# Channel-gate PSUM bank assignment and PE/ACT ordering in the prologue of a fused conv-gate and attention kernel

A Trainium2 kernel in raw Bass, reviewed for correctness before it was run.

## The reference

~~~python
import numpy as np
import jax
import jax.numpy as jnp
def _softmax(x, axis=-1):
    return jax.nn.softmax(x, axis=axis)
def _gelu(x):
    return jax.nn.gelu(x, approximate=True)
def _silu(x):
    return jax.nn.silu(x)
def _sigmoid(x):
    return jax.nn.sigmoid(x)
def _layernorm(x, axis=-1, eps=1e-05):
    m = jnp.mean(x, axis=axis, keepdims=True)
    v = jnp.var(x, axis=axis, keepdims=True)
    return (x - m) / jnp.sqrt(v + eps)
def _scatter_add(tgt, idx, src, axis=0):
    return tgt.at[idx].add(src)
def _segment_sum(src, seg, n):
    return jax.ops.segment_sum(src, seg, n)
kernel_name = 'mk_conv_seq_d2_conv_nchw256_r4_ece2c6'
def setup_inputs(seed: int=0):
    np.random.seed(seed)
    _w = jnp.asarray
    def _rec_inputs():
        import jax
        import jax.numpy as jnp
        _gk = jax.random.key(seed)
        x = -0.000125 + 0.9999 * jax.random.normal(jax.random.fold_in(_gk, 1), (32, 64, 16, 16), jnp.float32)
        return x
    x = _rec_inputs()
    def _L0_conv_setup():
        import jax, jax.numpy as jnp
        from jax import lax
        import numpy as np
        key = jax.random.key(seed)
        k1, k2, k3 = jax.random.split(key, 3)
        B, C, H, W = (32, 64, 16, 16)
        KC, KS = (5, 5)
        x = jax.random.normal(k1, (B, C, H, W), dtype=jnp.float32)
        w_c = jax.random.normal(k2, (1, 1, KC), dtype=jnp.float32) * 0.3
        w_s = jax.random.normal(k3, (1, 2, KS, KS), dtype=jnp.float32) * 0.2
        return {'x': x, 'w_c': w_c, 'w_s': w_s}
    _L0_conv_all = _L0_conv_setup()
    _L0_conv_in = {k: v for k, v in _L0_conv_all.items() if k in ('w_c', 'w_s')}
    del _L0_conv_all
    def _L1_conv_setup():
        import math
        import jax, jax.numpy as jnp
        import numpy as np
        CHANNELS = 64
        NUM_HEADS = 4
        GROUPS = 32
        EPS = 1e-05
        key = jax.random.key(seed)
        ks = jax.random.split(key, 7)
        b, c, h, w = (8, CHANNELS, 48, 48)
        return {'x': jax.random.normal(ks[0], (b, c, h, w), dtype=jnp.float32), 'gn_w': jax.random.uniform(ks[1], (c,), dtype=jnp.float32), 'gn_b': jax.random.normal(ks[2], (c,), dtype=jnp.float32) * 0.02, 'qkv_w': jax.random.normal(ks[3], (3 * c, c), dtype=jnp.float32) * (1.0 / math.sqrt(c)), 'qkv_b': jax.random.normal(ks[4], (3 * c,), dtype=jnp.float32) * 0.02, 'proj_w': jax.random.normal(ks[5], (c, c), dtype=jnp.float32) * (1.0 / math.sqrt(c)), 'proj_b': jax.random.normal(ks[6], (c,), dtype=jnp.float32) * 0.02}
    _L1_conv_all = _L1_conv_setup()
    _L1_conv_in = {k: v for k, v in _L1_conv_all.items() if k in ('gn_w', 'gn_b', 'qkv_w', 'qkv_b', 'proj_w', 'proj_b')}
    del _L1_conv_all
    return {'x': x, 'L0_conv_w_c': _L0_conv_in['w_c'], 'L0_conv_w_s': _L0_conv_in['w_s'], 'L1_conv_gn_w': _L1_conv_in['gn_w'], 'L1_conv_gn_b': _L1_conv_in['gn_b'], 'L1_conv_qkv_w': _L1_conv_in['qkv_w'], 'L1_conv_qkv_b': _L1_conv_in['qkv_b'], 'L1_conv_proj_w': _L1_conv_in['proj_w'], 'L1_conv_proj_b': _L1_conv_in['proj_b']}
def reference(x, L0_conv_w_c, L0_conv_w_s, L1_conv_gn_w, L1_conv_gn_b, L1_conv_qkv_w, L1_conv_qkv_b, L1_conv_proj_w, L1_conv_proj_b):
    import jax
    import jax.numpy as jnp
    def _L0_conv_ref(x, w_c, w_s):
        import jax, jax.numpy as jnp
        from jax import lax
        import numpy as np
        y = jnp.mean(x, axis=(2, 3))
        y = lax.conv_general_dilated(y[:, None, :], w_c, (1,), 'SAME')[:, 0, :]
        yc = jax.nn.sigmoid(x * y[:, :, None, None])
        avg_out = jnp.mean(yc, axis=1, keepdims=True)
        max_out = jnp.max(yc, axis=1, keepdims=True)
        sa_in = jnp.concatenate([avg_out, max_out], axis=1)
        sa = jax.nn.sigmoid(lax.conv_general_dilated(sa_in, w_s, (1, 1), 'SAME'))
        return yc * sa + x
    def _L1_conv_ref(x, gn_w, gn_b, qkv_w, qkv_b, proj_w, proj_b):
        import math
        import jax, jax.numpy as jnp
        import numpy as np
        CHANNELS = 64
        NUM_HEADS = 4
        GROUPS = 32
        EPS = 1e-05
        b, c, h, w = x.shape
        nh = NUM_HEADS
        hd = c // nh
        hw = h * w
        xg = x.reshape(b, GROUPS, c // GROUPS, h, w)
        mean = jnp.mean(xg, axis=(2, 3, 4), keepdims=True)
        var = jnp.mean(jnp.square(xg - mean), axis=(2, 3, 4), keepdims=True)
        xn = (xg - mean) * jax.lax.rsqrt(var + EPS)
        xn = xn.reshape(b, c, h, w) * gn_w[None, :, None, None] + gn_b[None, :, None, None]
        qkv = jnp.einsum('bchw,oc->bohw', xn, qkv_w) + qkv_b[None, :, None, None]
        q, k, v = jnp.split(qkv, 3, axis=1)
        q = q.reshape(b, nh, hd, hw)
        k = k.reshape(b, nh, hd, hw)
        v = v.reshape(b, nh, hd, hw)
        scale = 1.0 / math.sqrt(hd)
        attn = jnp.einsum('bndi,bndj->bnij', q, k) * scale
        attn = jax.nn.softmax(attn, axis=-1)
        out = jnp.einsum('bnij,bndj->bndi', attn, v)
        out = out.reshape(b, c, h, w)
        out = jnp.einsum('bchw,oc->bohw', out, proj_w) + proj_b[None, :, None, None]
        return x + out
    def _gn(v, G=32, eps=1e-05):
        B_, C_, H_, W_ = v.shape
        g = v.reshape(B_, G, C_ // G, H_, W_)
        m = jnp.mean(g, axis=(2, 3, 4), keepdims=True)
        s = jnp.var(g, axis=(2, 3, 4), keepdims=True)
        return ((g - m) / jnp.sqrt(s + eps)).reshape(v.shape)
    def _ln_c(v, eps=1e-06):
        m = jnp.mean(v, axis=1, keepdims=True)
        s = jnp.var(v, axis=1, keepdims=True)
        return (v - m) / jnp.sqrt(s + eps)
    def _ln_t(v, eps=1e-05):
        m = jnp.mean(v, axis=-1, keepdims=True)
        s = jnp.var(v, axis=-1, keepdims=True)
        return (v - m) / jnp.sqrt(s + eps)
    def _to_tokens(v):
        B_, C_, H_, W_ = v.shape
        return v.reshape(B_, C_, H_ * W_).transpose(0, 2, 1)
    def _from_tokens(t, like):
        B_, C_, H_, W_ = like.shape
        return t.transpose(0, 2, 1).reshape(B_, C_, H_, W_)
    x = _L0_conv_ref(x, L0_conv_w_c, L0_conv_w_s)
    x = _L1_conv_ref(x, L1_conv_gn_w, L1_conv_gn_b, L1_conv_qkv_w, L1_conv_qkv_b, L1_conv_proj_w, L1_conv_proj_b)
    return x
_drawn_inputs = setup_inputs
def setup_inputs(seed=0):
    import zlib
    import numpy as np
    out = dict(_drawn_inputs(seed))
    spreads = {}
    factors = {'L0_conv_w_c': 6.445,
     'L0_conv_w_s': 15.909,
     'L1_conv_gn_b': 2.963,
     'L1_conv_qkv_b': 3.23,
     'L1_conv_proj_b': 2.797}
    for name, (base, spread) in spreads.items():
        noise = np.random.default_rng([zlib.crc32(name.encode()), seed]).standard_normal(out[name].shape)
        drawn = base * np.exp(spread * noise) if base else spread * noise
        out[name] = jnp.asarray(drawn.astype(out[name].dtype))
    for name, factor in factors.items():
        out[name] = (out[name] * factor).astype(out[name].dtype)
    return out
~~~

## The kernel before

This version failed with a data race:

~~~text
PsumBankConflict: PSUM bank conflict (core 0): PE WRITE(bank2) and the earlier Activation READ(bank2) both use PSUM bank 2, partitions 0-31, and nothing orders them: the earlier instruction is Activation instruction #7 and engine PE is only synchronized with Activation instructions through #6. Two engines may not access one 2048-byte PSUM bank within the same 32-partition quadrant at the same time, reads included and whether or not their bytes overlap (here partitions 0-127 on Activation and 0-127 on PE): the bank is one single-ported RAM per partition and the hardware does not arbitrate. On trn2 the NEFF runs to completion and NRT reports TRAINIUM_NC_ERROR_TYPE_PSUM_COLLISION (NRT_EXEC_COMPLETED_WITH_ERR, code 1004), a colliding read can return corrupted data and a colliding Activation or DVE write is mostly dropped; measured for every pairing of a PE write, an Activation read or write and a DVE read or write in one block, clean across quadrants and across banks. Order the two with a semaphore wait, or put them on different banks. (neuron-cc's scheduler fences such pairs, in a pass concourse does not run; Tile serializes the accesses to each PSUM bank.)
Prior Instruction I-682 : ACT Activation wait:S[yconv_ready]>=2 out=[dt.float32@yscale_set+4:[[16, 128], [1, 4]]] in=[dt.float32@bank2_set+4:[[512, 128], [1, 4]], 0, 0.00390625, 0] func=ActivationFunctionType.Copy  update:S[ys_ready]++1
[cut]
~~~

~~~python
from contextlib import ExitStack
import concourse.bass as bass
from concourse import mybir
F32 = mybir.dt.float32
BF16 = mybir.dt.bfloat16
ALU = mybir.AluOpType
ACT = mybir.ActivationFunctionType
AX = mybir.AxisListType
P = 128
IMAGES, C, SIDE = 32, 64, 16
N = SIDE * SIDE
PAIRS = IMAGES // 2
HEADS, HD = 4, 16
TILES = N // P
KS = 5
GROUP = 4
GROUPS = PAIRS // GROUP
SLOTS = 6
KQ = SLOTS * HD
UNITS = 2 * HEADS
RING = 4
EARLY = 2
EPS = 1e-5
LEAD = HEADS
SCALE = float(HD) ** -0.5
KPAD = SIDE * (SIDE + KS - 1)
C_DX, C_BAND = 0, KS * SIDE
C_IDENT = C_BAND + KS * P
C_MEAN = C_IDENT + P
C_GROUP = C_MEAN + 2
C_END = C_GROUP + P
TSTRIDE = KPAD + P
def program(nc, x, w_rows, vecs, w_all, select, consts, out):
    ctx = ExitStack()
    with ctx:
        def sb(name, shape, dt=F32):
            return ctx.enter_context(nc.sbuf_tensor(name, shape, dt))
        def sem(name):
            return ctx.enter_context(nc.semaphore(name))
        bank = [ctx.enter_context(nc.psum_tensor(f"bank{i}", [P, 512], F32)) for i in range(8)]
        parts_dram = nc.dram_tensor("parts_dram", [RING, 3, 2, HD, HEADS * 2 * N], BF16).ap()
        gate_dram = nc.dram_tensor("gate_dram", [IMAGES, N], F32).ap()
        xall = sb("xall", [P, PAIRS, N])
        ycall = sb("ycall", [P, PAIRS, N])
        gate = sb("gate", [P, PAIRS, N])
        con = sb("con", [P, C_END])
        wall = sb("wall", [P, 448])
        vec = sb("vec", [P, 5])
        wrow = sb("wrow", [P, KS + 2 * KS * KS])
        ident = con[:, C_IDENT:C_IDENT + P]
        groupavg = con[:, C_GROUP:C_GROUP + P]
        identb = sb("identb", [P, P], BF16)
        ysum = sb("ysum", [P, PAIRS])
        tapprod = sb("tapprod", [P, P * KS])
        band = sb("band", [P, P])
        yscale = sb("yscale", [P, PAIRS])
        bandprod = sb("bandprod", [P, 2 * KS * SIDE * KS])
        bandrow = sb("bandrow", [P, TILES, 2, KS * SIDE])
        toep = sb("toep", [P, 2 * TILES * TSTRIDE])
        junk = sb("junk", [P, 1])
        maps = sb("maps", [P, TILES, 2, IMAGES])
        gate_s = sb("gate_s", [2 * GROUP, GROUPS, N])
        sel = sb("sel", [2 * GROUP, EARLY * P])
        warm = sb("warm", [P, 512], BF16)
        pbias = sb("pbias", [P, 1])
        bn6 = sb("bn6", [P, 6])
        mv = sb("mv", [P, 2])
        gmv = sb("gmv", [P, 2])
        negvar = sb("negvar", [P, 1])
        vareps = sb("vareps", [P, 1])
        gna = sb("gna", [P, 1])
        gnb = sb("gnb", [P, 1])
        xn = sb("xn", [P, RING, N])
        z32 = sb("z32", [P, 2 * N])
        rest = sb("rest", [P, 2 * N])
        parts = sb("parts", [P, RING, 3, 2 * N], BF16)
        qs = sb("qs", [P, RING, HEADS, 2, N], BF16)
        ks = sb("ks", [P, RING, HEADS, 2, N], BF16)
        negmax = sb("negmax", [P, RING, HEADS, 2, TILES], BF16)
        maxrow = sb("maxrow", [16, RING, P], BF16)
        pt = sb("pt", [P, UNITS, TILES, N])
        vs = sb("vs", [P, RING, TILES, 2, HEADS, 2 * HD])
        rstd = sb("rstd", [P, 1])
        mhalf = sb("mhalf", [P, 1])
        o_tok = sb("otok", [P, 2 * N // 32, 32])
        orec = sb("orec", [P, 2 * N // 32])
        onorm = sb("onorm", [P, 2 * N])
        yo = sb("yo", [P, RING, N])
        b_qk, b_v, b_p, w_gn, b_gn = (vec[:, i:i + 1] for i in range(5))
        w_qk = [wall[:, a * P:(a + 1) * P] for a in range(2)]
        w_v = wall[:, 256:384]
        w_p = wall[:, 384:448]
        gate_bank = bank[3]
        s_bank = [bank[0], bank[1]]
        st_bank = [bank[2], bank[3]]
        o_bank = bank[4]
        z_bank = bank[5]
        v_psum = bank[6][:, 0:256]
        mt_psum = bank[6][0:16, 320:384].bitcast(BF16)
        y_psum = bank[7][:, 0:256]
        gs_psum = bank[7][:, 0:2]
        rows_in, con_in, ident_in, wall_in, vec_in, sel_in = sem("rows_in"), sem("con_in"), sem("ident_in"), sem("wall_in"), sem("vec_in"), sem("sel_in")
        x_in = [sem(f"x_in{g}") for g in range(GROUPS)]
        mhalf_ready = sem("mhalf_ready")
        identb_ready, fixed_ready = sem("identb_ready"), sem("fixed_ready")
        ysum_ready, yconv_ready, ys_ready = sem("ysum_ready"), sem("yconv_ready"), sem("ys_ready")
        yc_ready, yt_ready, maps_done = sem("yc_ready"), sem("yt_ready"), sem("maps_done")
        warm_ready, spread_ready = sem("warm_ready"), sem("spread_ready")
        prod_ready, band_ready, toep_zero, toep_in = sem("prod_ready"), sem("band_ready"), sem("toep_zero"), sem("toep_in")
        tapprod_ready, tap_ready, tables_ready = sem("tapprod_ready"), sem("tap_ready"), sem("tables_ready")
        sconv_ready, gate_ready = sem("sconv_ready"), sem("gate_ready")
        gate_out = [sem(f"gate_out{g}") for g in range(GROUPS)]
        gate_in = [sem(f"gate_in{g}") for g in range(GROUPS)]
        pb_ready, pbias_ready = sem("pb_ready"), sem("pbias_ready")
        u_ready, x1_ready = sem("u_ready"), sem("x1_ready")
        gn_stat, gn_var, gn_affine = sem("gn_stat"), sem("gn_var"), sem("gn_affine")
        gs_ready, xn_ready = sem("gs_ready"), sem("xn_ready")
        z_ready, v_ready = sem("z_ready"), sem("v_ready")
        p1_ready, z32_ready = sem("p1_ready"), sem("z32_ready")
        split_step = sem("split_step")
        parts_out, stack_in = sem("parts_out"), [sem(f"stack_in{r}") for r in range(RING)]
        s_ready, max_done = sem("s_ready"), sem("max_done")
        mt_ready, mrow_ready, mrow_in = sem("mt_ready"), sem("mrow_ready"), sem("mrow_in")
        st_ready, exp_done = sem("st_ready"), sem("exp_done")
        vs_ready, pv_done = sem("vs_ready"), sem("pv_done")
        norm_step, y_ready = sem("norm_step"), sem("y_ready")
        rstd_ready = sem("rstd_ready")
        yo_ready, out_ready = sem("yo_ready"), sem("out_ready")
        stored = sem("stored")
        def wait(eng, semaphore, value):
            if not isinstance(value, int) or value > 0:
                eng.wait_ge(semaphore, value)
        def at(t, p):
            return t[:, p, :] if isinstance(p, int) else t[:, bass.ds(p, 1), :].rearrange("p a n -> p (a n)")
        AHEAD, BEHIND = 5, 2
        LOOP_FROM, LOOP_TO = 2, 10
        def pipeline(eng, turn, before):
            def peeled(turns):
                for k in turns:
                    if k in before:
                        before[k]()
                    turn(k, lambda d, k=k: (k + d) % RING, lambda d, k=k: 0 <= k + d < PAIRS,
                         lambda d, k=k: (k + d) // RING + 1)
            peeled(range(-AHEAD, LOOP_FROM))
            with eng.Fori(0, (LOOP_TO - LOOP_FROM) // RING, 1) as laps:
                for j in range(LOOP_FROM, LOOP_FROM + RING):
                    turn(laps * RING + j, lambda d, j=j: (j + d) % RING, lambda d: True,
                         lambda d, j=j: laps + ((j + d) // RING + 1))
            peeled(range(LOOP_TO, PAIRS + BEHIND))
        block = ctx.enter_context(nc.Block())
        @block.sync
        def _(sp):
            sp.dma_start(wrow[:, :], w_rows.partition_broadcast(P)).then_inc(rows_in, 16)
            sp.dma_start(con[:, 0:C_IDENT], consts[:, 0:C_IDENT]).then_inc(con_in, 16)
            for g in range(GROUPS):
                sp.dma_start(xall[:, g * GROUP:(g + 1) * GROUP, :],
                             x[2 * g * GROUP:2 * (g + 1) * GROUP].rearrange("(g i) c n -> (i c) g n", i=2)).then_inc(x_in[g], 16)
                if g == 0:
                    sp.dma_start(sel[:, :], select).then_inc(sel_in, 16)
                    sp.dma_start(con[:, C_IDENT:C_END], consts[:, C_IDENT:C_END]).then_inc(ident_in, 16)
            sp.wait_ge(toep_zero, 1)
            sp.wait_ge(band_ready, 2)
            for y in range(SIDE // TILES):
                r = slice(SIDE * y, SIDE * (y + 1))
                dst = toep[r, :].rearrange("p (a c) -> p a c", c=TSTRIDE)[:, :, y * SIDE:(y + KS) * SIDE]
                sp.dma_start(dst, bandrow[r, :, :, :].rearrange("p t m n -> p (t m) n")).then_inc(toep_in, 16)
            sp.dma_start(wall[:, :], w_all).then_inc(wall_in, 16)
            sp.dma_start(vec[:, :], vecs).then_inc(vec_in, 16)
            def gate_write(g):
                sp.wait_ge(gate_ready, g + 1)
                sp.dma_start(gate_dram[2 * g * GROUP:2 * (g + 1) * GROUP, :], gate_s[:, g, :]).then_inc(gate_out[g], 16)
            def gate_read(g):
                sp.wait_ge(gate_out[g], 16)
                for a in range(2):
                    src = gate_dram[2 * g * GROUP:2 * (g + 1) * GROUP, :].rearrange("(q i) n -> i q n", i=2)[a]
                    sp.dma_start(gate[C * a:C * (a + 1), g * GROUP:(g + 1) * GROUP, :],
                                 src.unsqueeze(0).broadcast_to([C, GROUP, N])).then_inc(gate_in[g], 16)
            def before_1():
                gate_read(1)
                gate_write(2)
                gate_write(3)
            def before0():
                gate_read(2)
                gate_read(3)
            gate_write(0)
            gate_read(0)
            def turn(k, slot, has, lap):
                if has(0):
                    wait(sp, mrow_ready, k + 1)
                    sp.dma_start(qs[KQ:KQ + 1, slot(0), :, :, :].rearrange("p h a (t n) -> p (h a t) n", t=TILES),
                                 maxrow[:, slot(0), :]).then_inc(mrow_in, 16)
                if has(2):
                    r = slot(2)
                    wait(sp, parts_out, 16 * (k + 3))
                    for first, q_parts, k_part in ((0, 3, 0), (3, 2, 1), (5, 1, 2)):
                        rows = slice(first * HD, (first + q_parts) * HD)
                        src_q = parts_dram[r, 0:q_parts, 0, :, :].rearrange("s d n -> d s n")
                        src_k = parts_dram[r, k_part, 1, :, :].unsqueeze(1).broadcast_to([HD, q_parts, HEADS * 2 * N])
                        sp.dma_start(qs[rows, r, :, :, :].rearrange("p h a n -> p (h a n)"), src_q).then_inc(stack_in[r], 16)
                        sp.dma_start(ks[rows, r, :, :, :].rearrange("p h a n -> p (h a n)"), src_k).then_inc(stack_in[r], 16)
                if has(3):
                    r = slot(3)
                    wait(sp, split_step, 3 * (k + 4))
                    sp.dma_start(parts_dram[r].rearrange("s g d (h n) -> (g d h) s n", h=HEADS), parts[:, r, :, :]).then_inc(parts_out, 16)
                if has(-2):
                    wait(sp, out_ready, k - 1)
                    if isinstance(k, int):
                        dst = out[2 * (k - 2):2 * (k - 1)].rearrange("i c n -> (i c) n")
                    else:
                        dst = out[bass.ds(2 * (k - 2), 2)].rearrange("i c n -> (i c) n")
                    sp.dma_start(dst, at(xall, k - 2)).then_inc(stored, 16)
            pipeline(sp, turn, {-2: lambda: gate_write(1), -1: before_1, 0: before0})
            sp.wait_ge(stored, 16 * PAIRS)
        @block.gpsimd
        def _(pool):
            nc.gpsimd.memset(mhalf[:, :], -0.5).then_inc(mhalf_ready, 1)
            nc.gpsimd.memset(warm[:, :], 0.0).then_inc(warm_ready, 1)
            nc.gpsimd.memset(toep[:, :], 0.0).then_inc(toep_zero, 1)
            pool.wait_ge(mhalf_ready, 1)
            pool.wait_ge(rows_in, 16)
            pool.wait_ge(con_in, 16)
            nc.gpsimd.tensor_tensor(tapprod[:, :].rearrange("p (c d) -> p c d", d=KS),
                                    con[:, C_BAND:C_IDENT].rearrange("p (c d) -> p c d", d=KS),
                                    wrow[:, 0:KS].unsqueeze(1).broadcast_to([P, P, KS]), ALU.mult).then_inc(tapprod_ready, 1)
            nc.gpsimd.memset(vs[:, :, :, :, :, :].rearrange("p r t a h d -> p (r t a h) d")[:, :, HD:2 * HD], 1.0).then_inc(fixed_ready, 1)
            pool.wait_ge(fixed_ready, 1)
            nc.gpsimd.memset(ks[KQ:KQ + 1, :, :, :, :], 1.0).then_inc(fixed_ready, 1)
            pool.wait_ge(fixed_ready, 2)
            def turn(k, slot, has, lap):
                if has(5) and not (isinstance(k, int) and k + 5 < EARLY):
                    pool.wait_ge(x1_ready, EARLY)
                    for g in [(k + 5) // GROUP] if isinstance(k, int) else range(1, GROUPS):
                        pool.wait_ge(gate_in[g], 32)
                    nc.gpsimd.tensor_tensor(at(ycall, k + 5), at(ycall, k + 5), at(gate, k + 5), ALU.mult).then_inc(u_ready, 1)
                    pool.wait_ge(u_ready, k + 6)
                    nc.gpsimd.tensor_tensor(at(xall, k + 5), at(ycall, k + 5), at(xall, k + 5), ALU.add).then_inc(x1_ready, 1)
                on_pool = has(3) and not (isinstance(k, int) and k + 3 == 0)
                if on_pool:
                    r = slot(3)
                    wait(pool, p1_ready, k + 4)
                    wait(pool, z32_ready, k + 4)
                    wait(pool, split_step, 3 * (k + 3))
                    nc.gpsimd.tensor_tensor(rest[:, :], z32[:, :], parts[:, r, 0, :], ALU.subtract).then_inc(split_step, 1)
                    wait(pool, split_step, 3 * (k + 3) + 1)
                if has(4):
                    wait(pool, gn_var, 3 * (k + 5))
                    nc.gpsimd.tensor_tensor(rstd[:, :], vareps[:, :], mhalf[:, :], ALU.pow).then_inc(rstd_ready, 1)
                if on_pool:
                    nc.gpsimd.tensor_scalar(parts[:, r, 1, :], rest[:, :], 1.0, 0.0, ALU.mult, ALU.add).then_inc(split_step, 1)
                    wait(pool, split_step, 3 * (k + 3) + 2)
                    nc.gpsimd.tensor_tensor(parts[:, r, 2, :], rest[:, :], parts[:, r, 1, :], ALU.subtract).then_inc(split_step, 1)
                if has(-2):
                    wait(pool, yo_ready, k - 1)
                    nc.gpsimd.tensor_tensor(at(xall, k - 2), yo[:, slot(-2), :], at(xall, k - 2), ALU.add).then_inc(out_ready, 1)
            pipeline(pool, turn, {})
        @block.scalar
        def _(act):
            act.wait_ge(mhalf_ready, 1)
            nc.scalar.activation(junk[:, :], mhalf[:, :], ACT.Sigmoid).then_inc(tables_ready, 1)
            def channel_gate(g):
                act.wait_ge(yconv_ready, g + 1)
                nc.scalar.activation(yscale[:, g * GROUP:(g + 1) * GROUP], bank[2][:, g * GROUP:(g + 1) * GROUP],
                                     ACT.Copy, scale=1.0 / N).then_inc(ys_ready, 1)
                act.wait_ge(ys_ready, g + 1)
                for p in range(g * GROUP, (g + 1) * GROUP):
                    nc.scalar.activation(ycall[:, p, :], xall[:, p, :], ACT.Sigmoid,
                                         scale=yscale[:, p:p + 1]).then_inc(yc_ready, 1)
            def spatial_gate(g):
                act.wait_ge(sconv_ready, g + 1)
                nc.scalar.activation(gate_s[:, g, :], bank[4][0:2 * GROUP, 0:N], ACT.Sigmoid).then_inc(gate_ready, 1)
            channel_gate(0)
            channel_gate(1)
            spatial_gate(0)
            channel_gate(2)
            channel_gate(3)
            act.wait_ge(ident_in, 16)
            nc.scalar.copy(identb[:, :], ident).then_inc(identb_ready, 1)
            act.wait_ge(pbias_ready, 1)
            def before_2():
                for g in range(1, GROUPS):
                    spatial_gate(g)
                act.wait_ge(tables_ready, 1)
                nc.scalar.activation(junk[:, :], mhalf[:, :], ACT.Exp).then_inc(tables_ready, 1)
            def turn(k, slot, has, lap):
                for u in range(UNITS):
                    if has(-1 if u < LEAD else 0):
                        wait(act, st_ready, UNITS * k + u - LEAD + 1)
                        if u == 0:
                            wait(act, pv_done, 2 * (k - 1))
                        if u == LEAD:
                            wait(act, pv_done, 2 * k - 1)
                        nc.scalar.activation(pt[:, (u + LEAD) % UNITS, :, :].rearrange("p t n -> p (t n)"), st_bank[u % 2][:, :],
                                             ACT.Exp, scale=SCALE).then_inc(exp_done, 1)
                    if u == 0 and has(0):
                        wait(act, mt_ready, k + 1)
                        nc.scalar.copy(maxrow[:, slot(0), :], mt_psum).then_inc(mrow_ready, 1)
                    if u == 1 and has(3):
                        wait(act, z_ready, k + 4)
                        wait(act, parts_out, 16 * k)
                        nc.scalar.activation(parts[:, slot(3), 0, :], z_bank[:, :], ACT.Identity, bias=b_qk).then_inc(p1_ready, 1)
                    if u == 2 and has(3):
                        wait(act, split_step, 3 * (k + 2) + 1)
                        nc.scalar.activation(z32[:, :], z_bank[:, :], ACT.Identity, bias=b_qk).then_inc(z32_ready, 1)
                    if u == 5 and has(1):
                        wait(act, v_ready, k + 2)
                        nc.scalar.copy(vs[:, slot(1), :, :, :, :].rearrange("p t a h d -> p (t a h) d")[:, :, 0:HD],
                                       v_psum.rearrange("p (g d) -> p g d", d=HD)).then_inc(vs_ready, 1)
                    if u == 6 and has(-2):
                        wait(act, y_ready, k - 1)
                        if not has(3):
                            wait(act, out_ready, k - 5)
                        nc.scalar.activation(yo[:, slot(-2), :], y_psum, ACT.Identity, bias=pbias[:, 0:1]).then_inc(yo_ready, 1)
                    if u == 7 and has(4):
                        wait(act, gn_affine, 2 * (k + 5))
                        nc.scalar.activation(xn[:, slot(4), :], at(xall, k + 4), ACT.Identity, bias=gnb[:, 0:1], scale=gna[:, 0:1]).then_inc(xn_ready, 1)
            pipeline(act, turn, {-2: before_2})
        @block.vector
        def _(dve):
            dve.wait_ge(rows_in, 16)
            dve.wait_ge(con_in, 16)
            rows = 2 * KS
            dx_mask = con[:, C_DX:C_DX + SIDE * KS].rearrange("p (x d) -> p x d", d=KS).unsqueeze(1).broadcast_to([P, rows, SIDE, KS])
            dx_w = wrow[:, KS:KS + rows * KS].rearrange("p (r d) -> p r d", d=KS).unsqueeze(2).broadcast_to([P, rows, SIDE, KS])
            nc.vector.tensor_tensor(bandprod[:, :].rearrange("p (r x d) -> p r x d", r=rows, d=KS), dx_mask, dx_w,
                                    ALU.mult).then_inc(prod_ready, 1)
            dve.wait_ge(prod_ready, 1)
            nc.vector.tensor_reduce(bandrow[:, 0, :, :].rearrange("p m n -> p (m n)"),
                                    bandprod[:, :].rearrange("p (n d) -> p n d", d=KS), AX.X, ALU.add).then_inc(band_ready, 1)
            dve.wait_ge(band_ready, 1)
            nc.vector.tensor_copy(bandrow[:, 1, :, :], bandrow[:, 0, :, :]).then_inc(band_ready, 1)
            dve.wait_ge(tapprod_ready, 1)
            nc.vector.tensor_reduce(band[:, :], tapprod[:, :].rearrange("p (c d) -> p c d", d=KS), AX.X, ALU.add).then_inc(tap_ready, 1)
            def ysums(g):
                dve.wait_ge(x_in[g], 16)
                nc.vector.tensor_reduce(ysum[:, g * GROUP:(g + 1) * GROUP], xall[:, g * GROUP:(g + 1) * GROUP, :],
                                        AX.X, ALU.add).then_inc(ysum_ready, 1)
            def channel_maps(g):
                for p in range(g * GROUP, (g + 1) * GROUP):
                    dve.wait_ge(yt_ready, p + 1)
                    product = bank[p % 2][:, 0:2 * (P + 2)].rearrange("p (t n) -> p t n", t=TILES)
                    nc.vector.tensor_reduce(maps[:, :, 1, 2 * p:2 * p + 2],
                                            product[:, :, 0:P].rearrange("p t (i c) -> p t i c", c=C),
                                            AX.X, ALU.max).then_inc(maps_done, 1)
                    nc.vector.tensor_copy(maps[:, :, 0, 2 * p:2 * p + 2], product[:, :, P:P + 2]).then_inc(maps_done, 1)
            def early_x1(p):
                dve.wait_ge(spread_ready, p + 1)
                nc.vector.tensor_tensor(ycall[:, p, :], ycall[:, p, :], gate_bank[:, p * N:(p + 1) * N], ALU.mult).then_inc(u_ready, 1)
                dve.wait_ge(u_ready, p + 1)
                nc.vector.tensor_tensor(xall[:, p, :], ycall[:, p, :], xall[:, p, :], ALU.add).then_inc(x1_ready, 1)
            def before_3():
                channel_maps(1)
            def before_2():
                channel_maps(2)
                channel_maps(3)
            ysums(0)
            ysums(1)
            channel_maps(0)
            ysums(2)
            ysums(3)
            dve.wait_ge(pb_ready, 1)
            dve.wait_ge(vec_in, 16)
            nc.vector.tensor_tensor(pbias[:, :], bank[5][:, 0:1], b_p, ALU.add).then_inc(pbias_ready, 1)
            def turn(k, slot, has, lap):
                def gn_stats(i):
                    p = k + 5
                    if i == 0:
                        wait(dve, x1_ready, p + 1)
                        op = nc.vector.bn_stats(bn6[:, :], at(xall, p))
                    elif i == 1:
                        op = nc.vector.bn_aggr(mv[:, :], bn6[:, :])
                    else:
                        wait(dve, gn_stat, 3 * p + 2)
                        op = nc.vector.scalar_tensor_tensor(mv[:, 1:2], mv[:, 0:1], mv[:, 0:1], mv[:, 1:2], ALU.mult, ALU.add)
                    op.then_inc(gn_stat, 1)
                def gn_group(i):
                    p = k + 4
                    if i == 0:
                        wait(dve, gs_ready, p + 1)
                        wait(dve, gn_affine, 2 * p)
                        op = nc.vector.tensor_scalar(gmv[:, :], gs_psum, -1.0, None, ALU.mult)
                    else:
                        wait(dve, gn_var, 3 * p + i)
                        if i == 1:
                            op = nc.vector.scalar_tensor_tensor(negvar[:, :], gmv[:, 0:1], gmv[:, 0:1], gmv[:, 1:2], ALU.mult, ALU.add)
                        else:
                            op = nc.vector.tensor_scalar(vareps[:, :], negvar[:, :], -1.0, EPS, ALU.mult, ALU.add)
                    op.then_inc(gn_var, 1)
                def gn_scale(i):
                    if i == 0:
                        wait(dve, rstd_ready, k + 5)
                        wait(dve, xn_ready, k + 4)
                        nc.vector.tensor_tensor(gna[:, :], rstd[:, :], w_gn, ALU.mult).then_inc(gn_affine, 1)
                    else:
                        wait(dve, gn_affine, 2 * (k + 4) + 1)
                        nc.vector.scalar_tensor_tensor(gnb[:, :], gmv[:, 0:1], gna[:, 0:1], b_gn, ALU.mult, ALU.add).then_inc(gn_affine, 1)
                def norm(i, d):
                    if i == 0:
                        wait(dve, pv_done, 2 * (k + d + 1))
                        op = nc.vector.transpose(o_tok[:, :, :].rearrange("p b c -> p (b c)"), o_bank[:, :])
                    else:
                        wait(dve, norm_step, 4 * (k + d) + i)
                        if i == 1:
                            op = nc.vector.reciprocal(orec[:, :], o_tok[:, :, HD])
                        elif i == 2:
                            op = nc.vector.tensor_tensor(o_tok[:, :, 0:HD], o_tok[:, :, 0:HD],
                                                         orec[:, :].unsqueeze(2).broadcast_to([P, 2 * N // 32, HD]), ALU.mult)
                        else:
                            op = nc.vector.transpose(onorm[:, :], o_tok[:, :, :].rearrange("p b c -> p (b c)"))
                    op.then_inc(norm_step, 1)
                for u in range(UNITS):
                    if u == 5 and has(5):
                        wait(dve, gn_stat, 3 * (k + 5) + 1)
                    if has(1):
                        wait(dve, s_ready, UNITS * (k + 1) + u + 1)
                        nc.vector.tensor_reduce(negmax[:, slot(1), u % HEADS, u // HEADS, :],
                                                s_bank[u % 2][:, :].rearrange("p (t n) -> p t n", t=TILES),
                                                AX.X, ALU.max, negate=True).then_inc(max_done, 1)
                    if u <= 2 and has(4):
                        gn_group(u)
                    if u <= 2 and has(-2):
                        norm(u + 1, -2)
                    if u == 2 and isinstance(k, int) and k + 3 == 0:
                        dve.wait_ge(p1_ready, 1)
                        dve.wait_ge(z32_ready, 1)
                        nc.vector.tensor_tensor(rest[:, :], z32[:, :], parts[:, 0, 0, :], ALU.subtract).then_inc(split_step, 1)
                        dve.wait_ge(split_step, 1)
                        nc.vector.tensor_copy(parts[:, 0, 1, :], rest[:, :]).then_inc(split_step, 1)
                        dve.wait_ge(split_step, 2)
                        nc.vector.tensor_tensor(parts[:, 0, 2, :], rest[:, :], parts[:, 0, 1, :], ALU.subtract).then_inc(split_step, 1)
                    if u == 3 and has(5):
                        gn_stats(0)
                    if u in (5, 6):
                        if has(4):
                            gn_scale(u - 5)
                        if has(5):
                            gn_stats(u - 4)
                    if u == 7 and has(-1):
                        norm(0, -1)
            pipeline(dve, turn, {-5: lambda: early_x1(0), -4: lambda: early_x1(1), -3: before_3, -2: before_2})
        @block.tensor
        def _(pe):
            pe.wait_ge(warm_ready, 1)
            for _ in range(16):
                pe.matmul(bank[6][:, :], warm[:, 0:P], warm[:, :], start=True, stop=True)
            def channel_conv(g):
                pe.wait_ge(ysum_ready, g + 1)
                pe.matmul(bank[2][:, g * GROUP:(g + 1) * GROUP], band[:, :], ysum[:, g * GROUP:(g + 1) * GROUP],
                          start=True, stop=True).then_inc(yconv_ready, 1)
            def transposes(g):
                for p in range(g * GROUP, (g + 1) * GROUP):
                    pe.wait_ge(yc_ready, p + 1)
                    if p >= 2:
                        pe.wait_ge(maps_done, 2 * (p - 1))
                    for t in range(TILES):
                        mm = pe.matmul(bank[p % 2][:, t * (P + 2):(t + 1) * (P + 2)], ycall[:, p, t * P:(t + 1) * P],
                                       con[:, C_IDENT:C_GROUP], start=True, stop=True)
                    mm.then_inc(yt_ready, 1)
            def spatial_conv(g):
                pe.wait_ge(maps_done, 2 * (g + 1) * GROUP)
                if g:
                    pe.wait_ge(gate_ready, g)
                for t in range(TILES):
                    for m in range(2):
                        c = (2 * t + m) * TSTRIDE - t * P + KS // 2 * SIDE
                        mm = pe.matmul(bank[4][0:2 * GROUP, 0:N], maps[:, t, m, 2 * g * GROUP:2 * (g + 1) * GROUP], toep[:, c:c + N],
                                       start=(t == 0 and m == 0), stop=(t == TILES - 1 and m == 1))
                mm.then_inc(sconv_ready, 1)
            def before_2():
                spatial_conv(1)
                transposes(2)
                transposes(3)
                spatial_conv(2)
                spatial_conv(3)
            pe.wait_ge(tap_ready, 1)
            channel_conv(0)
            pe.wait_ge(ident_in, 16)
            transposes(0)
            channel_conv(1)
            pe.wait_ge(wall_in, 16)
            pe.wait_ge(vec_in, 16)
            for a in range(2):
                mm = pe.matmul(bank[5][64 * a:64 * a + 64, 0:1], w_p, b_v, start=True, stop=True)
            mm.then_inc(pb_ready, 1)
            pe.wait_ge(toep_in, 16 * SIDE // TILES)
            spatial_conv(0)
            channel_conv(2)
            channel_conv(3)
            pe.wait_ge(gate_ready, 1)
            pe.wait_ge(sel_in, 16)
            for p in range(EARLY):
                pe.matmul(gate_bank[:, p * N:(p + 1) * N], sel[:, p * P:(p + 1) * P], gate_s[:, 0, :],
                          start=True, stop=True).then_inc(spread_ready, 1)
            pe.wait_ge(identb_ready, 1)
            pe.wait_ge(fixed_ready, 2)
            pe.wait_ge(pbias_ready, 1)
            def turn(k, slot, has, lap):
                def s(u):
                    a, h = u // HEADS, u % HEADS
                    wait(pe, max_done, UNITS * (k + 1) + u - 1)
                    if u == 0:
                        wait(pe, stack_in[slot(1)], lap(1) * 96)
                    for t in range(TILES):
                        mm = pe.matmul(s_bank[u % 2][:, t * N:(t + 1) * N], qs[0:KQ, slot(1), h, a, t * P:(t + 1) * P],
                                       ks[0:KQ, slot(1), h, a, :], start=True, stop=True)
                    mm.then_inc(s_ready, 1)
                def st(u):
                    d, unit = (-1, u + LEAD) if u < LEAD else (0, u - LEAD)
                    a, h = unit // HEADS, unit % HEADS
                    wait(pe, exp_done, UNITS * k + u - LEAD - 1)
                    if unit == 0:
                        wait(pe, mrow_in, 16 * (k + 1))
                    for t in range(TILES):
                        mm = pe.matmul(st_bank[u % 2][:, t * N:(t + 1) * N], ks[0:KQ + 1, slot(d), h, a, t * P:(t + 1) * P],
                                       qs[0:KQ + 1, slot(d), h, a, :], start=True, stop=True)
                    mm.then_inc(st_ready, 1)
                def pv(a, t):
                    if t == 0:
                        wait(pe, exp_done, UNITS * (k - 1) + HEADS * (a + 1))
                        if a == 0:
                            wait(pe, norm_step, 4 * (k - 2) + 1)
                            wait(pe, vs_ready, k)
                    for h in range(HEADS):
                        mm = pe.matmul(o_bank[32 * h:32 * h + 32, a * N:(a + 1) * N], vs[:, slot(-1), t, a, h, :],
                                       pt[:, HEADS * a + h, t, :], start=(t == 0), stop=(t == TILES - 1))
                    if t == TILES - 1:
                        mm.then_inc(pv_done, 1)
                def qk(a):
                    if a == 0:
                        wait(pe, xn_ready, k + 4)
                        wait(pe, z32_ready, k + 3)
                    mm = pe.matmul(z_bank[:, a * N:(a + 1) * N], w_qk[a], xn[:, slot(3), :], start=True, stop=True)
                    if a == 1:
                        mm.then_inc(z_ready, 1)
                def v():
                    wait(pe, mrow_ready, k + 1)
                    for t in range(TILES):
                        mm = pe.matmul(v_psum[:, t * P:(t + 1) * P], xn[:, slot(1), t * P:(t + 1) * P], w_v, start=True, stop=True)
                    mm.then_inc(v_ready, 1)
                def proj():
                    wait(pe, norm_step, 4 * (k - 1))
                    if has(4):
                        wait(pe, gn_var, 3 * (k + 4) + 1)
                    else:
                        wait(pe, yo_ready, k - 2)
                    for a in range(2):
                        mm = pe.matmul(y_psum[64 * a:64 * a + 64, :], w_p, onorm[:, a * N:(a + 1) * N], start=True, stop=True)
                    mm.then_inc(y_ready, 1)
                def groupstats():
                    wait(pe, gn_stat, 3 * (k + 6))
                    wait(pe, gn_var, 3 * (k + 4) + 1)
                    wait(pe, yo_ready, k - 1)
                    mm = pe.matmul(gs_psum, groupavg, mv[:, :], start=True, stop=True)
                    mm.then_inc(gs_ready, 1)
                def maxt():
                    wait(pe, max_done, UNITS * (k + 1))
                    wait(pe, vs_ready, k + 1)
                    mm = pe.transpose(mt_psum, negmax[:, slot(0), :, :, :].rearrange("p h a t -> p (h a t)"), identb[:, :])
                    mm.then_inc(mt_ready, 1)
                for u in range(UNITS):
                    if has(1):
                        s(u)
                    if has(-1 if u < LEAD else 0):
                        st(u)
                    if u == 0 and has(0):
                        maxt()
                    if u in (0, 1) and has(3):
                        qk(u)
                    if u in (2, 3) and has(-1):
                        pv(0, u - 2)
                    if u == 4 and has(1):
                        v()
                    if u == 4 and has(-2):
                        proj()
                    if u in (5, 6) and has(-1):
                        pv(1, u - 5)
                    if u == 7 and has(5):
                        groupstats()
            pipeline(pe, turn, {-4: lambda: transposes(1), -2: before_2})
def constants():
    import numpy as np
    c = np.zeros((P, C_END), np.float32)
    i, j = np.arange(P)[:, None], np.arange(P)[None, :]
    c[:, C_IDENT:C_IDENT + P] = i == j
    band = c[:, C_BAND:C_IDENT].reshape(P, P, KS)
    for d in range(KS):
        band[:, :, d] = (i // C == j // C) & (i - j + KS // 2 == d)
    c[:, C_BAND:C_IDENT] = band.reshape(P, P * KS)
    xp, d = np.arange(SIDE)[:, None], np.arange(KS)[None, :]
    for r in range(P):
        c[r, C_DX:C_DX + SIDE * KS] = (r % SIDE - xp + KS // 2 == d).reshape(-1)
    c[:, C_GROUP:C_GROUP + P] = 0.5 * (i // 2 == j // 2)
    c[:, C_MEAN:C_MEAN + 2] = (i // C == np.arange(2)[None, :]) / C
    sel = (np.arange(2 * GROUP)[:, None] == np.arange(EARLY * P)[None, :] // C).astype(np.float32)
    return c, sel
def kernel(x, L0_conv_w_c, L0_conv_w_s, L1_conv_gn_w, L1_conv_gn_b, L1_conv_qkv_w, L1_conv_qkv_b, L1_conv_proj_w, L1_conv_proj_b):
    import numpy as np
    import concourse.bacc as bacc
    from concourse.bass_utils import run_bass_kernel_spmd
    x, w_c, w_s, gn_w, gn_b, qkv_w, qkv_b, proj_w, proj_b = (np.asarray(a) for a in (
        x, L0_conv_w_c, L0_conv_w_s, L1_conv_gn_w, L1_conv_gn_b, L1_conv_qkv_w, L1_conv_qkv_b, L1_conv_proj_w, L1_conv_proj_b))
    w_rows = np.concatenate([w_c.reshape(-1), w_s[0, :, ::-1, :].reshape(-1)])
    qk = qkv_w[:2 * C].reshape(2, HEADS, HD, C).transpose(3, 0, 2, 1).reshape(C, 2 * C)
    w_all = np.zeros((P, 448), np.float32)
    w_all[0:C, 0:128] = qk
    w_all[C:P, 128:256] = qk
    w_all[0:C, 256:320] = qkv_w[2 * C:].T
    w_all[C:P, 320:384] = qkv_w[2 * C:].T
    vecs = np.zeros((P, 5), np.float32)
    vecs[:, 0] = qkv_b[:2 * C].reshape(2, HEADS, HD).transpose(0, 2, 1).reshape(-1)
    for h in range(HEADS):
        w_all[32 * h:32 * h + HD, 384:448] = proj_w[:, h * HD:(h + 1) * HD].T
        vecs[32 * h:32 * h + HD, 1] = qkv_b[2 * C + h * HD:2 * C + (h + 1) * HD]
    for i, v in ((2, proj_b), (3, gn_w), (4, gn_b)):
        vecs[0:C, i] = v
        vecs[C:P, i] = v
    con, sel = constants()
    arrays = {"x": x.reshape(IMAGES, C, N), "w_rows": w_rows, "vecs": vecs, "w_all": w_all, "select": sel, "consts": con}
    nc = bacc.Bacc("TRN2", target_bir_lowering=False, num_devices=1)
    args = [nc.dram_tensor(n, list(a.shape), F32, kind="ExternalInput").ap() for n, a in arrays.items()]
    out = nc.dram_tensor("out", [IMAGES, C, N], F32, kind="ExternalOutput").ap()
    program(nc, *args, out)
    r = run_bass_kernel_spmd(nc, [{n: np.ascontiguousarray(a) for n, a in arrays.items()}], core_ids=[0])
    return r.results[0]["out"].reshape(IMAGES, C, SIDE, SIDE)
~~~

## The change

The channel-attention convolution for each group of four image pairs now alternates between two PSUM banks, `bank[2]` and `bank[6]`, so the tensor engine can compute one group while the scalar engine evacuates the other. From the third group on, `channel_conv` also waits on `ys_ready`, so a bank is rewritten only after its previous contents have been copied into `yscale`. This is meant to remove the reported bank conflict without holding the tensor engine back for the latest group. The rest of the pipeline is unchanged.

~~~diff
--- before.py
+++ after.py
@@ -89,9 +89,9 @@
         b_qk, b_v, b_p, w_gn, b_gn = (vec[:, i:i + 1] for i in range(5))
         w_qk = [wall[:, a * P:(a + 1) * P] for a in range(2)]
         w_v = wall[:, 256:384]
         w_p = wall[:, 384:448]
-        gate_bank = bank[3]
+        yconv_bank, gate_bank = [bank[2], bank[6]], bank[3]
         s_bank = [bank[0], bank[1]]
         st_bank = [bank[2], bank[3]]
         o_bank = bank[4]
         z_bank = bank[5]
@@ -258,9 +258,9 @@
             act.wait_ge(mhalf_ready, 1)
             nc.scalar.activation(junk[:, :], mhalf[:, :], ACT.Sigmoid).then_inc(tables_ready, 1)
             def channel_gate(g):
                 act.wait_ge(yconv_ready, g + 1)
-                nc.scalar.activation(yscale[:, g * GROUP:(g + 1) * GROUP], bank[2][:, g * GROUP:(g + 1) * GROUP],
+                nc.scalar.activation(yscale[:, g * GROUP:(g + 1) * GROUP], yconv_bank[g % 2][:, g * GROUP:(g + 1) * GROUP],
                                      ACT.Copy, scale=1.0 / N).then_inc(ys_ready, 1)
                 act.wait_ge(ys_ready, g + 1)
                 for p in range(g * GROUP, (g + 1) * GROUP):
                     nc.scalar.activation(ycall[:, p, :], xall[:, p, :], ACT.Sigmoid,
@@ -443,9 +443,11 @@
             for _ in range(16):
                 pe.matmul(bank[6][:, :], warm[:, 0:P], warm[:, :], start=True, stop=True)
             def channel_conv(g):
                 pe.wait_ge(ysum_ready, g + 1)
-                pe.matmul(bank[2][:, g * GROUP:(g + 1) * GROUP], band[:, :], ysum[:, g * GROUP:(g + 1) * GROUP],
+                if g >= 2:
+                    pe.wait_ge(ys_ready, g - 1)
+                pe.matmul(yconv_bank[g % 2][:, g * GROUP:(g + 1) * GROUP], band[:, :], ysum[:, g * GROUP:(g + 1) * GROUP],
                           start=True, stop=True).then_inc(yconv_ready, 1)
             def transposes(g):
                 for p in range(g * GROUP, (g + 1) * GROUP):
                     pe.wait_ge(yc_ready, p + 1)
~~~

## The check

The check is the build for the chip, then a run in the instruction-level simulator with its race detector on. The run must end, and the outputs must be finite and agree with the reference within bounds. The ways it can end:

A. it passes
B. a data race: two accesses to the same memory (SBUF, PSUM or DRAM) that nothing orders, a PSUM bank conflict among them
C. a semaphore race: a wait that different increments can meet, or an increment or clear that is not ordered with a wait and can change what the wait sees
D. deadlock or hang: instructions wait on each other for ever, whether the build finds the cycle, the simulator stops, or the run times out
E. NaN or inf turns up in an output or on the way
F. wrong values: finite, but they differ from the reference by more than the check allows
G. a read of memory that was never written or still holds another tile's data, or an access out of bounds
H. the build refuses the kernel: no space, an operand or instruction that the hardware rules do not allow, or a check of the builder such as low-precision accumulation
I. the chip stops the program with an error

## The review, before the run

**The edited banks**
- Bank 2: `channel_conv(0)` and `channel_conv(2)` write, `channel_gate(0)` and `channel_gate(2)` read. `channel_conv(2)` waits `ys_ready >= 1`, which is the copy of group 0. Safe.
- Bank 6: the warm-up matmuls write first, on PE, with no reader. `channel_conv(3)` waits `ys_ready >= 2`, which is the copy of group 1. Safe.
- Later users: `v()` and `maxt()` on bank 6 and `st()` on bank 2 come after `pe.wait_ge(identb_ready, 1)`. ACT raises that after `channel_gate(3)`. Safe.
- `ys_ready` has four increments, all from ACT in order. The new waits need 1 and 2.
- No cycle: `channel_gate(1)` needs only `yconv_ready >= 2`, from `channel_conv(1)`, which is earlier on PE.

**Other prologue banks**
- Banks 0/1: `transposes` waits `maps_done >= 2*(p-1)`, so the DVE reads of pair p-2 are complete. `yt_ready` is raised only on the last matmul of a pair. Safe.
- Bank 4: `spatial_conv(g)` waits `gate_ready >= g`. The first `pv` waits on `exp_done`, which follows `spatial_gate(3)` on ACT. Safe.
- Bank 5: `pb_ready` is raised after both column tiles, and PE waits `pbias_ready` before `qk`. Safe.

**Bank 3, the doubtful place**

PE runs
`for p in range(EARLY): pe.matmul(gate_bank[:, p * N:(p + 1) * N], ...).then_inc(spread_ready, 1)`.
With `EARLY = 2` and `N = 256`, p=0 writes columns 0–255 and p=1 writes columns 256–511. Both land in the one 2 KiB bank, on all 128 partitions.

DVE runs `early_x1(0)`: `dve.wait_ge(spread_ready, p + 1)`, a wait for 1. It then reads `gate_bank[:, 0:256]`.

A value of 1 proves only that the p=0 matmul has finished. The p=1 matmul follows with no wait on DVE, and DVE does not wait for it. Before this read DVE's only other PE-derived waits are `yt_ready` and `pb_ready`, both raised earlier in PE's stream. `u_ready` comes after the read. No edge orders the DVE read of bank 3 against the second PE write.

Disjoint columns do not help. The Trainium skill's "PSUM — Partial Sum Buffer" page makes the unit of collision the bank and 32-partition quadrant, reads included. The earlier tool message says the same: "whether or not their bytes overlap". That message also shows that ordering is judged by synchronisation. It counted PE's knowledge of Activation instructions "through #6" against a read it called earlier.

Real overlap is likely too. PE's `channel_conv(3)` needs `ysums(3)`, after which DVE has only a one-column add before it parks on `spread_ready`. It is released while p=1 streams 256 fp32 columns.

The previous run stopped at `channel_conv(2)`, which precedes this loop on PE, so that run says nothing about bank 3. Waiting for `spread_ready >= EARLY` in both calls, or placing the two outputs in different banks, would close it.

**Steady state**
- Bank 7: `groupstats` waits `gn_var` and `yo_ready`; `proj` waits `gn_var`, or `yo_ready` in the tail.
- Bank 6: `v()` waits `mrow_ready`; `maxt` waits `vs_ready`.
- Banks 0/1 and 2/3: writes wait on `max_done` and `exp_done` two units back.
- Trips k=-5..-1 chain without a cycle. `transposes(1)` at k=-4 needs only DVE's k=-3 entry, which depends on the k=-5 and k=-4 `groupstats` in the right order: DVE's k=-4 turn needs `gs_ready >= 1`, raised at k=-5.
- `gate_in[g]` is 2×16 against a wait of 32. `toep_in` is 8×16 = 128 against 128.

**Numerics, shapes and uninitialised reads**

The edit moves only the location of a four-column result. `channel_gate` reads exactly the columns its convolution wrote, so no value changes.

The least trust belongs to the `spread_ready` loop on `gate_bank`, paired with `early_x1(0)`.

Chances: A 5%, B 89%, C 1%, D 1%, E 0.5%, F 2%, G 0.5%, H 0.5%, I 0.5%.

Forecast: B.

## The result

The version failed with a data race.

~~~text
PsumBankConflict: PSUM bank conflict (core 0): DVE READ(bank3) and the earlier PE WRITE(bank3) both use PSUM bank 3, partitions 0-31, and nothing orders them: the earlier instruction is PE instruction #36 and engine DVE is only synchronized with PE instructions through #35. Two engines may not access one 2048-byte PSUM bank within the same 32-partition quadrant at the same time, reads included and whether or not their bytes overlap (here partitions 0-127 on PE and 0-127 on DVE): the bank is one single-ported RAM per partition and the hardware does not arbitrate. On trn2 the NEFF runs to completion and NRT reports TRAINIUM_NC_ERROR_TYPE_PSUM_COLLISION (NRT_EXEC_COMPLETED_WITH_ERR, code 1004), a colliding read can return corrupted data and a colliding Activation or DVE write is mostly dropped; measured for every pairing of a PE write, an Activation read or write and a DVE read or write in one block, clean across quadrants and across banks. Order the two with a semaphore wait, or put them on different banks. (neuron-cc's scheduler fences such pairs, in a pass concourse does not run; Tile serializes the accesses to each PSUM bank.)
Prior Instruction I-2110 :  PE Matmult out=[dt.float32@bank3_set+256:[[512, 128], [1, 256]]] in=[dt.float32@gate_s_set:[[1024, 8], [1, 256]], dt.float32@sel_set+128:[[256, 8], [1, 128]]] start_tensor_calc=True stop_tensor_calc=True tile_size=(32, 128) tile_position=(0, 0)  update:S[spread_ready]++1
Current Instruction I-1287 : DVE TensorTensor wait:S[spread_ready]>=1 out=[dt.float32@ycall_set:[[4096, 128], [1, 256]]] in=[dt.float32@ycall_set:[[4096, 128], [1, 256]], dt.float32@bank3_set:[[512, 128], [1, 256]]] op=AluOpType.mult  update:S[u_ready]++1
~~~

## The repair

A later version passed the same check. Against the failing version:

~~~diff
--- before.py
+++ after.py
@@ -90,7 +90,7 @@
         w_qk = [wall[:, a * P:(a + 1) * P] for a in range(2)]
         w_v = wall[:, 256:384]
         w_p = wall[:, 384:448]
-        yconv_bank, gate_bank = [bank[2], bank[6]], bank[3]
+        yconv_bank, gate_bank = [bank[2], bank[6]], [bank[3], bank[4]]
         s_bank = [bank[0], bank[1]]
         st_bank = [bank[2], bank[3]]
         o_bank = bank[4]
@@ -344,7 +344,7 @@
                     nc.vector.tensor_copy(maps[:, :, 0, 2 * p:2 * p + 2], product[:, :, P:P + 2]).then_inc(maps_done, 1)
             def early_x1(p):
                 dve.wait_ge(spread_ready, p + 1)
-                nc.vector.tensor_tensor(ycall[:, p, :], ycall[:, p, :], gate_bank[:, p * N:(p + 1) * N], ALU.mult).then_inc(u_ready, 1)
+                nc.vector.tensor_tensor(ycall[:, p, :], ycall[:, p, :], gate_bank[p][:, 0:N], ALU.mult).then_inc(u_ready, 1)
                 dve.wait_ge(u_ready, p + 1)
                 nc.vector.tensor_tensor(xall[:, p, :], ycall[:, p, :], xall[:, p, :], ALU.add).then_inc(x1_ready, 1)
             def before_3():
@@ -490,7 +490,7 @@
             pe.wait_ge(gate_ready, 1)
             pe.wait_ge(sel_in, 16)
             for p in range(EARLY):
-                pe.matmul(gate_bank[:, p * N:(p + 1) * N], sel[:, p * P:(p + 1) * P], gate_s[:, 0, :],
+                pe.matmul(gate_bank[p][:, 0:N], sel[:, p * P:(p + 1) * P], gate_s[:, 0, :],
                           start=True, stop=True).then_inc(spread_ready, 1)
             pe.wait_ge(identb_ready, 1)
             pe.wait_ge(fixed_ready, 2)
~~~

## Which parts matter

Each of these was run through the same check:

- only the part of the repair at lines 347 to 347 (from `nc.vector.tensor_tensor(ycall[:, p, :], ycall[:, p, :], gate_bank[:, p`) of the failing version: was refused by the build ("IndexError: too many indices for AP: access pattern is 1-dimensional, but 2 were indexed /   line 144, in pipeline: peeled(range(-AHEAD, LOOP_FROM)) /   line 141, in peeled: before[k]()")
- only the part of the repair at lines 493 to 493 (from `pe.matmul(gate_bank[:, p * N:(p + 1) * N], sel[:, p * P:(p + 1) * P], `) of the failing version: was refused by the build ("IndexError: too many indices for AP: access pattern is 1-dimensional, but 2 were indexed /   line 623, in kernel: program(nc, *args, out) /   line 440, in program: @block.tensor")
- the repair without its part at lines 93 to 93 (from `yconv_bank, gate_bank = [bank[2], bank[6]], bank[3]`) of the failing version: was refused by the build ("IndexError: too many indices for AP: access pattern is 1-dimensional, but 2 were indexed /   line 144, in pipeline: peeled(range(-AHEAD, LOOP_FROM)) /   line 141, in peeled: before[k]()")

## Why

**The fault.** `gate_bank` is the single bank `bank[3]`. The tensor engine fills it with two matmuls in `for p in range(EARLY):`, each writing `gate_bank[:, p * N:(p + 1) * N]` and each ending in `.then_inc(spread_ready, 1)`. With `EARLY = 2` and `N = 256`, p=0 takes columns 0–255 and p=1 takes columns 256–511. Together they fill exactly one 2 KiB bank, on all 128 partitions.

The vector engine's `early_x1(p)` begins with `dve.wait_ge(spread_ready, p + 1)`. For p=0 that is a wait for 1, which the first matmul meets alone. The vector engine may then read columns 0–255 of bank 3. The second matmul has no wait of its own before it writes columns 256–511 of the same bank. Nothing orders that write against the read in either direction.

**How the message arises.** The prior instruction writes `bank3_set+256` from `sel_set+128`, which is the p=1 matmul. The current one carries `wait:S[spread_ready]>=1` and reads `bank3_set` from offset 0, which is the multiply in `early_x1(0)`.

The instruction numbers agree when matmuls are counted in PE code order:

- 16 warm-up matmuls;
- 1 for `channel_conv(0)`;
- 8 for `transposes(0)`;
- 1 for `channel_conv(1)`;
- 2 for the projected bias;
- 4 for `spatial_conv(0)`;
- 2 for `channel_conv(2)` and `channel_conv(3)`.

That makes 34, so p=0 is #35 and p=1 is #36. A wait for 1 synchronises DVE "through #35", one short. The columns are disjoint, but the rule goes by bank and quadrant.

**The repair.** `gate_bank` becomes `[bank[3], bank[4]]`, and both the writer and the reader use `gate_bank[p][:, 0:N]`. The p=1 write now goes to another bank than the one `early_x1(0)` reads, so the shared resource is gone. That is a cure and not a silencing: `early_x1(1)` still waits for 2 before it reads bank 4.

Bank 4 is free at that moment. Its last users were `spatial_conv(0)` on PE and `spatial_gate(0)` on ACT, and the loop is preceded by `pe.wait_ge(gate_ready, 1)`. The next writer, `spatial_conv(1)`, waits for `maps_done` to reach 16. The last eight of those counts come from `channel_maps(1)`, which follows `early_x1(1)` in DVE code order.

**What the partial runs show.** The three changed lines are one edit: one makes `gate_bank` a list and two index it. In every subset that was run, `gate_bank` is still one tensor but is indexed as a list, and the build refused it with an `IndexError`. Those refusals say nothing of the race; they show only that the indexing lines cannot change while `gate_bank` is one tensor. Moving the columns to `0:N` should not matter in itself, since the change of bank does the work (not run).

**The change under review.** The `yconv_bank` edit has no part in this fault. The report has moved past both later channel convolutions, and the passing version keeps the edit. The fault lies in the assignment of `bank[3]` to `gate_bank`, which the edit carried over unchanged, and in the matmul loop and `early_x1`, which it did not touch.

**Not settled.** Whether the two accesses overlapped in simulated time is not shown; the message says only that nothing orders them. Making both calls wait for `spread_ready >= EARLY` should also order them, at the cost of a later start for p=0 (not run). Whether the alternating banks and the `ys_ready` wait are both needed was not tested either.

## On a chip

Yes, if the two accesses overlap in time: the Trainium skill's page "PSUM — Partial Sum Buffer" reports that a TensorE write and a VectorE read in one bank and quadrant raise `PSUM_COLLISION`, end with status 1004 and mostly corrupt the read, even at disjoint columns. Here that could put wrong gate values into pair 0. Overlap is plausible, because the completion of the p=0 matmul releases the read and the p=1 matmul follows it directly, but no chip run is shown.

## The review in hindsight

The review was right, in both the letter and the exact pair of instructions. The deciding step was "A value of 1 proves only that the p=0 matmul has finished." It then listed the vector engine's other waits on PE progress and found none that covers the second matmul. It also saw that the earlier report concerned an instruction before this loop, so bank 3 had not yet been tested. Of its two suggested fixes, separate banks is the one that passed; the wait for `EARLY` was not run.

Two sentences are weaker than the rest. "Real overlap is likely too" goes beyond what the run shows, since the report speaks of missing order and not of timing.

The remark that DVE's k=-3 entry "depends on the k=-5 and k=-4 `groupstats`" is wrong for k=-4. On PE that `groupstats` comes after `transposes(1)`, so such a dependence would be a cycle. The wait in `gn_group` at k=-4 is for `gs_ready` to reach 1, which k=-5 supplies, as the review itself says after the colon of the same sentence.

## What to carry to other kernels

When several matmuls fill parts of one PSUM bank and each raises a counter, a reader that waits for its own part is not ordered by that wait against the writes still to come into that bank. Check whether the reader waits for the last of those writes, whether each later write waits for the read, as `channel_conv` does with `ys_ready`, or whether each separately consumed part has its own bank; the last is what passed here for `gate_bank`. After one bank conflict is repaired, go on through every later sharing of a bank, because the earlier report says nothing about code beyond the point where it stopped. If a part moves to another bank, check that bank's last users before it and next users after it, on every engine.
